# A change to a kernel

A Trainium2 kernel in Tile for eight cores. Each change is traced through the code before it is run; then its result is given, and at the end why.

## The inputs

From the reference program:

~~~python
kernel_name = 'mk_adj_resnorm_d4_adj_r2_63b20f'
~~~

The reference program's inputs, by name, type and shape, before any split over the cores:

~~~text
x: bfloat16 [64, 128, 128]
adj: bfloat16 [64, 128, 128]
L0_gnn_W: bfloat16 [128, 256]
L0_gnn_b: bfloat16 [128]
L1_gnn_W: bfloat16 [128, 128]
L1_gnn_a: bfloat16 [256]
L2_gnn_weight: bfloat16 [128, 128]
L2_gnn_bias: bfloat16 [128]
L3_gnn_W1: bfloat16 [256, 128]
L3_gnn_b1: bfloat16 [128]
L3_gnn_W2: bfloat16 [128, 128]
L3_gnn_b2: bfloat16 [128]
L3_gnn_gamma: bfloat16 [128]
L3_gnn_beta: bfloat16 [128]
~~~

## The kernel

This version passes the check below. Lines that stand in the diff are not repeated here, as marked.

~~~python
from concourse import mybir, bass
from concourse.masks import make_identity
BF = mybir.dt.bfloat16
F32 = mybir.dt.float32
AF = mybir.ActivationFunctionType
# ... lines 6 to 12 stand in the diff
    s = ("core_a", "core_b", "hbm")
    return {"x": (s, None, None), "adj": (s, None, None)}
def kernel(tc, ins, outs):
    nc = tc.nc
    V, S, G, T = nc.vector, nc.scalar, nc.gpsimd, nc.tensor
    out = outs[0]
# ... lines 19 to 32 stand in the diff
            return pp.tile(shape, dt, name="pre", tag="pre")
        S.preload_act_table_set("natural_log_exp_and_others")
        xs = cp.tile([128, NB, 128], BF, name="xs")
        adj = cp.tile([128, NB, 128], BF, name="adj")
        w0 = cp.tile([128, 256], BF, name="w0")
        b0r = cp.tile([1, 128], BF, name="b0r")
        w1 = cp.tile([128, 129], BF, name="w1")
        a_bc = cp.tile([128, 256], BF, name="a_bc")
        w2 = cp.tile([128, 128], BF, name="w2")
        b2l_bc = cp.tile([128, 128], BF, name="b2l_bc")
        w31 = cp.tile([128, 2, 128], BF, name="w31")
        w32 = cp.tile([128, 128], BF, name="w32")
        b31r = cp.tile([1, 128], BF, name="b31r")
        rows = cp.tile([128, 3, 128], BF, name="rows")
        cols = cp.tile([128, 2], BF, name="cols")
        D = nc.sync.dma_start
        def bc(ap, n):
            return ap.unsqueeze(0).broadcast_to([128, n])
        S.dma_start(out=w0[:], in_=ins["L0_gnn_W"][:, :])
        D(out=xs[:, 0:2, :], in_=ins["x"][0:2].rearrange("b n d -> n b d"))
        D(out=adj[:, 0:2, :], in_=ins["adj"][0:2].rearrange("b n d -> n b d"))
        D(out=b0r[:], in_=ins["L0_gnn_b"][:].unsqueeze(0))
        D(out=w1[:, 0:128], in_=ins["L1_gnn_W"][:, :])
        D(out=a_bc[:], in_=bc(ins["L1_gnn_a"][:], 256))
        D(out=w2[:], in_=ins["L2_gnn_weight"][:, :])
        D(out=b2l_bc[:], in_=bc(ins["L2_gnn_bias"][:], 128))
        D(out=xs[:, 2:NB, :], in_=ins["x"][2:NB].rearrange("b n d -> n b d"))
        D(out=adj[:, 2:NB, :], in_=ins["adj"][2:NB].rearrange("b n d -> n b d"))
        D(out=w31[:], in_=ins["L3_gnn_W1"][:, :].rearrange("(t h) k -> h t k", t=2))
        D(out=b31r[:], in_=ins["L3_gnn_b1"][:].unsqueeze(0))
        D(out=w32[:], in_=ins["L3_gnn_W2"][:, :])
        for k, nme in enumerate(["L3_gnn_b2", "L3_gnn_gamma", "L3_gnn_beta"]):
            D(out=rows[:, k, :], in_=bc(ins[nme][:], 128))
        with nc.allow_non_contiguous_dma(reason="bias columns"):
            D(out=cols[:, 0:1], in_=ins["L3_gnn_b1"][:].unsqueeze(1))
            D(out=cols[:, 1:2], in_=ins["L3_gnn_b2"][:].unsqueeze(1))
        ident = cp.tile([128, 128], BF, name="ident")
        make_identity(nc, ident[:])
        ones1 = cp.tile([1, 128], BF, name="ones1")
        V.memset(ones1[:], 1.0)
        onesd = cp.tile([128, 128], BF, name="onesd")
        V.memset(onesd[:], 1.0 / 128)
        epsc = cp.tile([128, 1], F32, name="epsc")
        V.memset(epsc[:], EPS)
        wab = cp.tile([128, 256], BF, name="wab")
        warep = cp.tile([128, 2, 128], BF, name="warep")
        w2c = cp.tile([128, 128], BF, name="w2c")
        w2g = cp.tile([128, 128], BF, name="w2g")
        b2cg = cp.tile([128, 128], BF, name="b2cg")
        b2col = cp.tile([128, 1], F32, name="b2col")
        nb1 = cp.tile([128, 1], F32, name="nb1")
        w2cT = cp.tile([128, 128], BF, name="w2cT")
        deg = cp.tile([128, NB], F32, name="deg")
        rdeg = cp.tile([128, NB], F32, name="rdeg")
        dis = cp.tile([128, NB], F32, name="dis")
        def setup_l0():
            p = psum([128, 2, 128], BF)
            T.transpose(p[:, 0, :], w0[:, 0:128], ident[:])
            T.transpose(p[:, 1, :], w0[:, 128:256], ident[:])
            S.copy(wab[:], p[:].rearrange("p a b -> p (a b)"))
        def setup_l1():
            tmpa = cp.tile([128, 2, 128], F32, name="tmpa")
            V.tensor_tensor(tmpa[:], w1[:, 0:128].unsqueeze(1).broadcast_to([128, 2, 128]),
                            a_bc[:].rearrange("p (t o) -> p t o", t=2), ALU.mult)
            wa = cp.tile([128, 2], F32, name="wa")
            V.reduce_sum(wa[:], tmpa[:], axis=X)
            V.tensor_copy(w1[:, 128:129], wa[:, 1:2])
            V.tensor_copy(warep[:], wa[:].unsqueeze(2).broadcast_to([128, 2, 128]))
        def setup_l3():
            mean2 = cp.tile([128, 2], F32, name="mean2")
            V.reduce_sum(mean2[:, 0:1], w32[:], axis=X)
            V.reduce_sum(mean2[:, 1:2], rows[:, 0, :], axis=X)
            V.tensor_scalar(mean2[:], mean2[:], 1.0 / 128, None, ALU.mult)
            V.tensor_scalar(w2c[:], w32[:], mean2[:, 0:1], None, ALU.subtract)
            V.scalar_tensor_tensor(w2g[:], w32[:], mean2[:, 0:1], rows[:, 1, :], ALU.subtract, ALU.mult)
            V.scalar_tensor_tensor(b2cg[:], rows[:, 0, :], mean2[:, 1:2], rows[:, 1, :], ALU.subtract, ALU.mult)
            V.tensor_scalar(b2col[:], cols[:, 1:2], mean2[:, 1:2], None, ALU.subtract)
            V.tensor_scalar(nb1[:], cols[:, 0:1], -1.0, None, ALU.mult)
            p = psum([128, 128], BF)
            T.transpose(p[:], w2c[:], ident[:])
            S.copy(w2cT[:], p[:])
        def setup_deg(sl):
            n = sl.stop - sl.start
            V.reduce_sum(deg[:, sl], adj[:, sl, :], axis=X)
            V.reciprocal(rdeg[:, sl], deg[:, sl])
        def setup_dis():
            d1 = cp.tile([128, NB], F32, name="d1")
            V.tensor_scalar(d1[:], deg[:], 1.0, None, ALU.add)
            z1 = cp.tile([128, NB], F32, name="z1")
            V.tensor_scalar(z1[:], d1[:], 0.0, None, ALU.is_equal)
            V.tensor_tensor(d1[:], d1[:], z1[:], ALU.add)
            S.activation(d1[:], d1[:], AF.Ln)
            S.activation(d1[:], d1[:], AF.Exp, scale=-0.5)
            V.tensor_scalar(z1[:], z1[:], -1.0, 1.0, ALU.mult, ALU.add)
            V.tensor_tensor(dis[:], d1[:], z1[:], ALU.mult)
        def ln_stats(r):
            st = wp.tile([128, 6], F32, name="st")
            V.bn_stats(st[:], r)
            mv = wp.tile([128, 2], F32, name="mv")
            V.bn_aggr(mv[:], st[:])
            return mv
        def ln_rstd(mv):
            rs = wp.tile([128, 1], F32, name="rs")
            S.activation(rs[:], mv[:, 1:2], AF.Ln, bias=epsc[:, 0:1])
            S.activation(rs[:], rs[:], AF.Exp, scale=-0.5)
            return rs
# ... lines 139 to 323 stand in the diff
            if is_p(c):
                V.tensor_scalar(mts[c][:], mts[c][:], 0.0, None, ALU.max)
                return
            d = st_[c // 8]
            q = c % 8
# ... lines 329 to 335 stand in the diff
            mT = mts[t // 2]
            hh = t % 2
            y = yp.tile([128, 8, 128], F32, name="y")
            T.matmul(y[:, 0:4, :].rearrange("p a b -> p (a b)")[:, 0:WARM], w2c[:], mT[:, hh * 8:hh * 8 + 4, :].rearrange("p a b -> p (a b)")[:, 0:WARM],
                     start=True, stop=True)
            for k in range(2):
                T.matmul(y[:, k * 4:(k + 1) * 4, :].rearrange("p a b -> p (a b)"), w2c[:],
                         mT[:, hh * 8 + k * 4:hh * 8 + (k + 1) * 4, :].rearrange("p a b -> p (a b)"), start=True, stop=True)
            return y
        def sq_half(t, y):
# ... lines 346 to 369 stand in the diff
            ve = d["ve"]
            S.activation(ve[:], ve[:], AF.Ln, bias=epsc[:, 0:1])
            S.activation(ve[:], ve[:], AF.Exp, scale=-0.5)
            w = kp.tile([128, 128], BF, name="w")
            G.tensor_tensor(w[:], ve[:], d["aT"], ALU.mult)
            d["w"] = w
        def f_chunk(f):
# ... lines 377 to 482 stand in the diff
~~~

## The check

Each version is built for the chip and then run in the instruction-level simulator with its race detector on. The run must end, and the outputs must be finite and agree with the reference within bounds. A version can fail by a data race, a semaphore race, a deadlock, NaN or inf, wrong values, a read of memory that it has not written, or a refusal by the build. The simulator fills memory that was never written with NaN and refuses most reads of bytes that still belong to an earlier tile. Tile gives a tile its slot at its first write; tiles of one tag take their slots in the order in which the code first writes them, while other ready work may be reordered; a deadlock over slots is found when the kernel is built.

## Change 1, to the kernel above

~~~diff
--- before.py
+++ after.py
@@ -6,7 +6,7 @@
 ALU = mybir.AluOpType
 X = mybir.AxisListType.X
 NB = 8
-PSET = (1, 3, 5, 7)
+PCH = frozenset(c for c in range(5, 64) if c % 2)
 WARM = 128
 EPS = 1e-5
 def input_shard_spec():
@@ -19,14 +19,14 @@
     from contextlib import ExitStack
     with ExitStack() as es:
         cp = es.enter_context(tc.tile_pool(name="const", bufs=1))
-        wp = es.enter_context(tc.tile_pool(name="work", bufs=3))
-        kp = es.enter_context(tc.tile_pool(name="keep", bufs=5))
+        wp = es.enter_context(tc.tile_pool(name="work", bufs=2))
+        kp = es.enter_context(tc.tile_pool(name="keep", bufs=3))
         bp = es.enter_context(tc.tile_pool(name="big", bufs=3))
-        mp = es.enter_context(tc.tile_pool(name="mt", bufs=5))
+        mp = es.enter_context(tc.tile_pool(name="mt", bufs=6))
         dp = es.enter_context(tc.tile_pool(name="dram", bufs=5, space=bass.MemoryType.DRAM))
         yp = es.enter_context(tc.tile_pool(name="yps", bufs=2, space=bass.MemoryType.PSUM))
         ap = es.enter_context(tc.tile_pool(name="aps", bufs=1, space=bass.MemoryType.PSUM))
-        pp = es.enter_context(tc.tile_pool(name="pps", bufs=2, space=bass.MemoryType.PSUM))
+        pp = es.enter_context(tc.tile_pool(name="pps", bufs=3, space=bass.MemoryType.PSUM))
         E = mybir.EngineType
         es.enter_context(tc.manual_schedule(engines={E.PE, E.Activation, E.DVE, E.Pool}))
         def psum(shape, dt=F32):
@@ -139,185 +139,221 @@
         def ln_apply(outap, r, mv, rs):
             V.tensor_scalar(outap, r, mv[:, 0:1], rs[:, 0:1], ALU.subtract, ALU.mult)
         st_ = {}
-        def prelude(b):
-            x = xs[:, b, :]
-            A = adj[:, b, :]
+        def pair_ln_stats(r, mv):
+            for j in range(2):
+                st = wp.tile([128, 6], F32, name="st")
+                V.bn_stats(st[:], r[:, j, :])
+                V.bn_aggr(mv[:, j, :], st[:])
+        def pair_rstd(mv):
+            rs = wp.tile([128, 2], F32, name="rs2")
+            S.activation(rs[:], mv[:, :, 1], AF.Ln, bias=epsc[:, 0:1])
+            S.activation(rs[:], rs[:], AF.Exp, scale=-0.5)
+            return rs
+        def pair_apply(o, r, mv, rs):
+            for j in range(2):
+                V.tensor_scalar(o[:, j, :], r[:, j, :], mv[:, j, 0:1], rs[:, j:j + 1], ALU.subtract, ALU.mult)
+        def wt(shape, name, dt=BF):
+            return wp.tile(shape, dt, name=name)
+        def kt(shape, name, dt=BF):
+            return kp.tile(shape, dt, name=name)
+        def prelude(pr):
+            b0 = 2 * pr
+            bs = (b0, b0 + 1)
+            x = xs[:, b0:b0 + 2, :]
+            p = psum([128, 2, 2, 128], BF)
+            for j, b in enumerate(bs):
+                T.transpose(p[:, j, 0, :], xs[:, b, :], ident[:])
+                T.transpose(p[:, j, 1, :], adj[:, b, :], ident[:])
+            yield "E"
+            xaT = kt([128, 2, 2, 128], "xaT")
+            S.copy(xaT[:], p[:])
+            yield "P"
+            p = psum([128, 2, 256])
+            for j in range(2):
+                T.matmul(p[:, j, :], xaT[:, j, 0, :], wab[:], start=True, stop=False)
+                T.matmul(p[:, j, 0:128], ones1[:], b0r[:], start=False, stop=True)
+            yield "E"
+            pu = wt([128, 2, 256], "pu")
+            S.copy(pu[:], p[:])
+            yield "P"
+            p = psum([128, 2, 128])
+            for j, b in enumerate(bs):
+                T.matmul(p[:, j, :], adj[:, b, :], pu[:, j, 128:256], start=True, stop=True)
+            yield "E"
+            t = wt([128, 2, 128], "t")
+            for j, b in enumerate(bs):
+                V.scalar_tensor_tensor(t[:, j, :], p[:, j, :], rdeg[:, b:b + 1], pu[:, j, 0:128], ALU.mult, ALU.add)
+            r = wt([128, 2, 128], "r")
+            V.scalar_tensor_tensor(r[:], t[:], 0.0, x, ALU.max, ALU.add)
+            mv = wt([128, 2, 2], "mv2", F32)
+            pair_ln_stats(r, mv)
+            yield "E"
+            rs = pair_rstd(mv)
+            yield "E"
+            x1 = wt([128, 2, 128], "x1")
+            pair_apply(x1, r, mv, rs)
+            yield "P"
             p = psum([128, 2, 128], BF)
-            T.transpose(p[:, 0, :], x, ident[:])
-            T.transpose(p[:, 1, :], A, ident[:])
-            yield 1
-            xaT = kp.tile([128, 2, 128], BF, name="xaT")
-            S.copy(xaT[:], p[:])
-            xT, aT = xaT[:, 0, :], xaT[:, 1, :]
-            yield 1
-            p = psum([128, 256])
-            T.matmul(p[:], xT, wab[:], start=True, stop=False)
-            T.matmul(p[:, 0:128], ones1[:], b0r[:], start=False, stop=True)
-            yield 1
-            pu = wp.tile([128, 256], BF, name="pu")
-            S.copy(pu[:], p[:])
-            yield 1
-            p = psum([128, 128])
-            T.matmul(p[:], A, pu[:, 128:256], start=True, stop=True)
-            yield 1
-            t = wp.tile([128, 128], F32, name="t")
-            V.scalar_tensor_tensor(t[:], p[:], rdeg[:, b:b + 1], pu[:, 0:128], ALU.mult, ALU.add)
-            r = wp.tile([128, 128], F32, name="r")
-            V.scalar_tensor_tensor(r[:], t[:], 0.0, x, ALU.max, ALU.add)
-            mv = ln_stats(r[:])
-            yield 1
-            yield 1
-            rs = ln_rstd(mv)
-            yield 1
-            yield 1
-            x1 = wp.tile([128, 128], BF, name="x1")
-            ln_apply(x1[:], r[:], mv, rs)
-            yield 1
-            p = psum([128, 128], BF)
-            T.transpose(p[:], x1[:], ident[:])
-            yield 1
-            x1T = wp.tile([128, 128], BF, name="x1T")
+            for j in range(2):
+                T.transpose(p[:, j, :], x1[:, j, :], ident[:])
+            yield "E"
+            x1T = wt([128, 2, 128], "x1T")
             S.copy(x1T[:], p[:])
-            yield 1
-            p = psum([128, 385])
-            T.matmul(p[:, 0:128], warep[:, 0, :], x1T[:], start=True, stop=True)
-            T.matmul(p[:, 128:256], warep[:, 1, :], x1T[:], start=True, stop=True)
-            T.matmul(p[:, 256:385], x1T[:], w1[:], start=True, stop=True)
-            yield 1
-            nsm = wp.tile([128, 1], F32, name="nsm")
-            V.reduce_max(nsm[:], p[:, 128:256], axis=X)
-            sm = nsm[:, 0:1]
-            hx = wp.tile([128, 129], BF, name="hx")
-            G.memset(hx[:, 128:129], 1.0)
-            S.copy(hx[:, 0:128], p[:, 256:384])
-            yield 1
-            yield 1
-            pq = wp.tile([128, 2], F32, name="pq")
-            V.tensor_scalar(pq[:, 0:1], p[:, 384:385], sm, None, ALU.subtract)
-            V.tensor_scalar(pq[:, 1:2], pq[:, 0:1], 0.2, None, ALU.mult)
-            ab = wp.tile([128, 2, 128], F32, name="ab")
-            V.tensor_scalar(ab[:, 0, :], p[:, 0:128], sm, 0.0, ALU.add, ALU.min)
-            V.scalar_tensor_tensor(ab[:, 1, :], p[:, 0:128], sm, ab[:, 0, :], ALU.add, ALU.subtract, reverse1=True)
-            yield 1
-            yield 1
+            yield "P"
+            p = psum([128, 2, 2, 128])
+            for j in range(2):
+                T.matmul(p[:, j, 1, :], warep[:, 1, :], x1T[:, j, :], start=True, stop=True)
+                T.matmul(p[:, j, 0, :], warep[:, 0, :], x1T[:, j, :], start=True, stop=True)
+            ph = psum([128, 2, 129])
+            for j in range(2):
+                T.matmul(ph[:, j, :], x1T[:, j, :], w1[:], start=True, stop=True)
+            yield "E"
+            sm = wt([128, 2], "sm", F32)
+            V.reduce_max(sm[:], p[:, :, 1, :], axis=X)
+            s8 = wt([128, 2, 2], "s8", F32)
+            V.tensor_scalar(s8[:, 0, :], sm[:], 0.8, None, ALU.mult)
+            V.tensor_scalar(s8[:, 1, :], sm[:], -0.8, None, ALU.mult)
+            pq = wt([128, 2, 2], "pq", F32)
+            V.tensor_tensor(pq[:, 0, :], ph[:, :, 128], sm[:], ALU.subtract)
+            V.tensor_scalar(pq[:, 1, :], pq[:, 0, :], 0.2, None, ALU.mult)
+            hx = wt([128, 2, 129], "hx")
+            G.memset(hx[:, :, 128:129], 1.0)
+            S.copy(hx[:, :, 0:128], ph[:, :, 0:128])
+            yield "E"
+            AB = wt([128, 2, 2, 128], "AB")
             S.activation(pq[:], pq[:], AF.Exp)
-            AB = wp.tile([128, 2, 128], BF, name="AB")
-            S.activation(AB[:], ab[:], AF.Exp, scale=0.8)
-            yield 1
-            yield 1
-            ET = wp.tile([128, 128], BF, name="ET")
-            t1 = wp.tile([128, 128], BF, name="t1")
-            V.tensor_scalar(t1[:], AB[:, 1, :], pq[:, 1:2], None, ALU.mult)
-            V.scalar_tensor_tensor(ET[:], AB[:, 0, :], pq[:, 0:1], t1[:], ALU.mult, ALU.max)
-            yield 1
-            p = psum([128, 257])
-            T.matmul(p[:, 0:128], aT, hx[:, 0:128], start=True, stop=True)
-            T.matmul(p[:, 128:257], ET[:], hx[:], start=True, stop=True)
-            yield 1
-            aw = wp.tile([128, 128], F32, name="aw")
-            S.copy(aw[:], p[:, 0:128])
-            rd = wp.tile([128, 1], F32, name="rd")
-            V.reciprocal(rd[:], p[:, 256:257])
-            yield 1
-            yield 1
-            o = wp.tile([128, 128], F32, name="o")
-            V.scalar_tensor_tensor(o[:], p[:, 128:256], rd[:, 0:1], aw[:], ALU.mult, ALU.add)
-            r = wp.tile([128, 128], F32, name="r")
-            V.scalar_tensor_tensor(r[:], o[:], 0.2, o[:], ALU.mult, ALU.max)
-            r2 = wp.tile([128, 128], F32, name="r2")
-            V.tensor_tensor(r2[:], r[:], x1[:], ALU.add)
-            mv = ln_stats(r2[:])
-            yield 1
-            yield 1
-            rs = ln_rstd(mv)
-            yield 1
-            yield 1
-            x2 = wp.tile([128, 128], BF, name="x2")
-            ln_apply(x2[:], r2[:], mv, rs)
-            yield 1
-            p = psum([128, 128], BF)
-            T.transpose(p[:], x2[:], ident[:])
-            yield 1
-            x2T = wp.tile([128, 128], BF, name="x2T")
+            for j in range(2):
+                S.activation(AB[:, j, 0, :], p[:, j, 0, :], AF.Exp, scale=0.8, bias=s8[:, 0, j:j + 1])
+                S.activation(AB[:, j, 1, :], p[:, j, 0, :], AF.Exp, scale=-0.8, bias=s8[:, 1, j:j + 1])
+            yield "P"
+            p = psum([128, 2, 128])
+            for j in range(2):
+                T.matmul(p[:, j, :], xaT[:, j, 1, :], hx[:, j, 0:128], start=True, stop=True)
+            yield "E"
+            for j in range(2):
+                for h in range(2):
+                    V.tensor_scalar(AB[:, j, h, :], AB[:, j, h, :], 1.0, pq[:, h, j:j + 1], ALU.min, ALU.mult)
+            ET = wt([128, 2, 128], "ET")
+            V.tensor_tensor(ET[:], AB[:, :, 0, :], AB[:, :, 1, :], ALU.max)
+            aw = wt([128, 2, 128], "aw")
+            S.copy(aw[:], p[:])
+            yield "P"
+            p = psum([128, 2, 129])
+            for j in range(2):
+                T.matmul(p[:, j, :], ET[:, j, :], hx[:, j, :], start=True, stop=True)
+            yield "E"
+            rd = wt([128, 2], "rd", F32)
+            V.reciprocal(rd[:], p[:, :, 128])
+            o = wt([128, 2, 128], "o")
+            for j in range(2):
+                V.scalar_tensor_tensor(o[:, j, :], p[:, j, 0:128], rd[:, j:j + 1], aw[:, j, :], ALU.mult, ALU.add)
+            r1 = wt([128, 2, 128], "r1")
+            V.scalar_tensor_tensor(r1[:], o[:], 0.2, o[:], ALU.mult, ALU.max)
+            r = wt([128, 2, 128], "r")
+            V.tensor_tensor(r[:], r1[:], x1[:], ALU.add)
+            mv = wt([128, 2, 2], "mv2", F32)
+            pair_ln_stats(r, mv)
+            yield "E"
+            rs = pair_rstd(mv)
+            yield "E"
+            x2 = wt([128, 2, 128], "x2")
+            pair_apply(x2, r, mv, rs)
+            yield "P"
+            p = psum([128, 2, 128], BF)
+            for j in range(2):
+                T.transpose(p[:, j, :], x2[:, j, :], ident[:])
+            xb = wt([128, 2, 128], "xb")
+            G.tensor_tensor(xb[:], x2[:], b2l_bc[:].unsqueeze(1).broadcast_to([128, 2, 128]), ALU.add)
+            yield "E"
+            x2T = wt([128, 2, 128], "x2T")
             S.copy(x2T[:], p[:])
-            xb = wp.tile([128, 128], F32, name="xb")
-            G.tensor_tensor(xb[:], x2[:], b2l_bc[:], ALU.add)
-            yield 1
-            p = psum([128, 128])
-            T.matmul(p[:], x2T[:], w2[:], start=True, stop=True)
-            yield 1
-            s = wp.tile([128, 128], BF, name="s")
-            S.activation(s[:], p[:], AF.Copy, scale=dis[:, b:b + 1])
-            yield 1
-            p = psum([128, 128])
-            T.matmul(p[:], aT, s[:], start=True, stop=False)
-            T.matmul(p[:], ident[:], s[:], start=False, stop=True)
-            yield 1
-            r = wp.tile([128, 128], F32, name="r")
-            V.scalar_tensor_tensor(r[:], p[:], dis[:, b:b + 1], xb[:], ALU.mult, ALU.add)
-            mv = ln_stats(r[:])
-            yield 1
-            yield 1
-            rs = ln_rstd(mv)
-            yield 1
-            yield 1
-            x3 = kp.tile([128, 128], BF, name="x3")
-            ln_apply(x3[:], r[:], mv, rs)
-            yield 1
-            p = psum([128, 128], BF)
-            T.transpose(p[:], x3[:], ident[:])
-            yield 1
-            x3T = wp.tile([128, 128], BF, name="x3T")
+            yield "P"
+            p = psum([128, 2, 128])
+            for j in range(2):
+                T.matmul(p[:, j, :], x2T[:, j, :], w2[:], start=True, stop=True)
+            yield "E"
+            s = wt([128, 2, 128], "s")
+            for j, b in enumerate(bs):
+                S.activation(s[:, j, :], p[:, j, :], AF.Copy, scale=dis[:, b:b + 1])
+            yield "P"
+            p = psum([128, 2, 128])
+            for j in range(2):
+                T.matmul(p[:, j, :], xaT[:, j, 1, :], s[:, j, :], start=True, stop=False)
+                T.matmul(p[:, j, :], ident[:], s[:, j, :], start=False, stop=True)
+            yield "E"
+            r = wt([128, 2, 128], "r")
+            for j, b in enumerate(bs):
+                V.scalar_tensor_tensor(r[:, j, :], p[:, j, :], dis[:, b:b + 1], xb[:, j, :], ALU.mult, ALU.add)
+            mv = wt([128, 2, 2], "mv2", F32)
+            pair_ln_stats(r, mv)
+            yield "E"
+            rs = pair_rstd(mv)
+            yield "E"
+            x3 = kt([128, 2, 128], "x3")
+            pair_apply(x3, r, mv, rs)
+            yield "P"
+            p = psum([128, 2, 128], BF)
+            for j in range(2):
+                T.transpose(p[:, j, :], x3[:, j, :], ident[:])
+            yield "E"
+            x3T = wt([128, 2, 128], "x3T")
             S.copy(x3T[:], p[:])
-            yield 1
-            pq = psum([128, 4, 128])
-            p, p2 = pq[:, 0:2, :], pq[:, 2:4, :]
-            T.matmul(p.rearrange("p a b -> p (a b)"), x3T[:], w31[:].rearrange("p a b -> p (a b)"), start=True, stop=False)
-            T.matmul(p[:, 0, :], ones1[:], b31r[:], start=False, stop=True)
-            T.matmul(p2[:, 0, :], w31[:, 0, :], x3T[:], start=True, stop=True)
-            T.matmul(p2[:, 1, :], w31[:, 1, :], x3T[:], start=True, stop=True)
-            yield 1
-            uh = kp.tile([128, 2, 128], BF, name="uh")
-            S.copy(uh[:], p)
-            ud = dp.tile([128, 128], BF, name="ud")
-            D(out=ud[:], in_=uh[:, 0, :])
-            mf = bp.tile([128, 128, 128], BF, name="mf")
-            for h in range(4):
-                D(out=mf[:, h * 32:(h + 1) * 32, :],
-                  in_=ud[h * 32:(h + 1) * 32, :].unsqueeze(0).broadcast_to([128, 32, 128]))
-            nhj = kp.tile([128, 128], BF, name="nhj")
-            G.tensor_scalar(nhj[:], uh[:, 1, :], -1.0, None, ALU.mult)
-            nu = kp.tile([128, 128, 2], BF, name="nu")
-            S.activation(nu[:], p2[:, 0, :].unsqueeze(2).broadcast_to([128, 128, 2]), AF.Identity, scale=-1.0, bias=nb1[:, 0:1])
-            hjT = kp.tile([128, 128], BF, name="hjT")
-            S.copy(hjT[:], p2[:, 1, :])
-            yield 1
-            p = psum([128, 128])
-            T.matmul(p[:], w2c[:], nu[:, :, 0], start=True, stop=True)
-            yield 1
-            cT = wp.tile([128, 128], BF, name="cT")
+            yield "P"
+            p = psum([128, 2, 2, 128])
+            T.matmul(p[:, 0, :, :], w31[:, 0, :], x3T[:], start=True, stop=True)
+            T.matmul(p[:, 1, :, :], w31[:, 1, :], x3T[:], start=True, stop=True)
+            ph = psum([128, 2, 2, 128])
+            for j in range(2):
+                T.matmul(ph[:, j, :, :], x3T[:, j, :], w31[:], start=True, stop=False)
+                T.matmul(ph[:, j, 0, :], ones1[:], b31r[:], start=False, stop=True)
+            yield "E"
+            nu = kt([128, 2, 128, 2], "nu")
+            S.activation(nu[:], p[:, 0, :, :].unsqueeze(3).broadcast_to([128, 2, 128, 2]), AF.Identity, scale=-1.0, bias=nb1[:, 0:1])
+            hjT = kt([128, 2, 128], "hjT")
+            V.tensor_copy(hjT[:], p[:, 1, :, :])
+            uh = kt([128, 2, 2, 128], "uh")
+            S.copy(uh[:], ph[:])
+            ud = dp.tile([128, 2, 128], BF, name="ud")
+            D(out=ud[:], in_=uh[:, :, 0, :])
+            mfs = []
+            for j in range(2):
+                mf = bp.tile([128, 128, 128], BF, name="mf")
+                for h in range(2):
+                    D(out=mf[:, h * 64:(h + 1) * 64, :],
+                      in_=ud[h * 64:(h + 1) * 64, j, :].unsqueeze(0).broadcast_to([128, 64, 128]))
+                mfs.append(mf)
+            nhj = kt([128, 2, 128], "nhj")
+            G.tensor_scalar(nhj[:], uh[:, :, 1, :], -1.0, None, ALU.mult)
+            yield "P"
+            p = psum([128, 2, 128])
+            T.matmul(p[:], w2c[:], nu[:, :, :, 0], start=True, stop=True)
+            yield "E"
+            cT = wt([128, 2, 128], "cT")
             S.activation(cT[:], p[:], AF.Identity, scale=-1.0, bias=b2col[:, 0:1])
-            c2 = kp.tile([128, 128], BF, name="c2")
-            G.tensor_tensor(c2[:], cT[:], cT[:], ALU.mult)
-            for q in PSET:
-                G.memset(c2[:, q * 16:(q + 1) * 16], 0.0)
-            yield 1
-            p = psum([128, 128])
+            c2 = kt([128, 2, 128], "c2")
+            V.tensor_tensor(c2[:], cT[:], cT[:], ALU.mult)
+            for j, b in enumerate(bs):
+                for q in range(8):
+                    if is_p(b * 8 + q):
+                        G.memset(c2[:, j, q * 16:(q + 1) * 16], 0.0)
+            yield "P"
+            p = psum([128, 2, 128])
             T.matmul(p[:], w2cT[:], cT[:], start=True, stop=True)
-            yield 1
-            g2 = kp.tile([128, 128], BF, name="g2")
+            yield "E"
+            g2 = kt([128, 2, 128], "g2")
             S.mul(g2[:], p[:], 2.0 / 128)
-            st_[b] = dict(x3=x3, aT=aT, uh=uh, nhj=nhj, mf=mf, nu=nu, hjT=hjT, c2=c2, g2=g2)
-            yield 1
+            for j, b in enumerate(bs):
+                st_[b] = dict(x3=x3[:, j, :], aT=xaT[:, j, 1, :], hj=uh[:, j, 1, :], nhj=nhj[:, j, :], mf=mfs[j],
+                              nu=nu[:, j, :, :], hjT=hjT[:, j, :], c2=c2[:, j, :], g2=g2[:, j, :])
         mts, sqs = {}, {}
         def is_p(c):
-            return c % 8 in PSET
+            return c in PCH
         def p_chunk(c):
             d = st_[c // 8]
             q = c % 8
             mT = mp.tile([128, 16, 128], BF, name="mT")
             G.tensor_tensor(
-                mT[:], d["hjT"][:].unsqueeze(1).broadcast_to([128, 16, 128]),
+                mT[:], d["hjT"].unsqueeze(1).broadcast_to([128, 16, 128]),
                 d["nu"][:, q * 16:(q + 1) * 16, 0:1].broadcast_to([128, 16, 128]), ALU.subtract)
             mts[c] = mT
         def a_chunk(c):
@@ -329,7 +365,7 @@
             mT = mp.tile([128, 16, 128], BF, name="mT")
             V.tensor_tensor(
                 mT[:].rearrange("p i (j t) -> p i j t", t=2),
-                d["hjT"][:].rearrange("p (j t) -> p j t", t=2).unsqueeze(1).broadcast_to([128, 16, 64, 2]),
+                d["hjT"].rearrange("p (j t) -> p j t", t=2).unsqueeze(1).broadcast_to([128, 16, 64, 2]),
                 d["nu"][:, q * 16:(q + 1) * 16, :].unsqueeze(2).broadcast_to([128, 16, 64, 2]), ALU.max)
             mts[c] = mT
         def b_half(t):
@@ -346,24 +382,23 @@
             sq = mp.tile([128, 8, 128], BF, name="sq")
             S.activation(sq[:], y[:], AF.Square, bias=b2col[:, 0:1] if is_p(t // 2) else 0.0)
             sqs[t] = sq
+        acc = ap.tile([128, 4, 128], F32, name="acc")
         def d_half(t):
             b, hc = divmod(t, 16)
             d = st_[b]
-            if hc == 0:
-                d["var"] = ap.tile([128, 128], F32, name="var")
-                T.matmul(d["var"][:], onesd[:], d["c2"][:], start=True, stop=False)
-            var = d["var"]
+            var = acc[:, b % 2, :]
             mT, sq = mts[t // 2], sqs.pop(t)
+            T.matmul(var[:, hc * 8:hc * 8 + 8], onesd[:], d["c2"][:, hc * 8:hc * 8 + 8], start=True, stop=False)
             for k in range(0 if is_p(t // 2) else 8):
                 i = hc * 8 + k
                 T.matmul(var[:, i:i + 1], mT[:, (t % 2) * 8 + k, :], d["g2"][:, i:i + 1], start=False, stop=False)
             for k in range(8):
                 i = hc * 8 + k
-                T.matmul(var[:, i:i + 1], sq[:, k, :], onesd[:, 0:1], start=False, stop=(i == 127))
+                T.matmul(var[:, i:i + 1], sq[:, k, :], onesd[:, 0:1], start=False, stop=(k == 7))
         def w_1(b):
             d = st_[b]
             ve = wp.tile([128, 128], F32, name="ve")
-            V.tensor_scalar(ve[:], d["var"][:], 0.0, None, ALU.max)
+            V.tensor_scalar(ve[:], acc[:, b % 2, :], 0.0, None, ALU.max)
             d["ve"] = ve
         def w_2(b):
             d = st_[b]
@@ -377,106 +412,108 @@
             d = st_[f // 8]
             q = f % 8
             sl = d["mf"][:, q * 16:(q + 1) * 16, :]
-            V.tensor_tensor(sl, sl, d["nhj"][:].unsqueeze(1).broadcast_to([128, 16, 128]), ALU.max)
+            V.tensor_tensor(sl, sl, d["nhj"].unsqueeze(1).broadcast_to([128, 16, 128]), ALU.max)
         def g_chunk(b, q):
             d = st_[b]
             w, mf = d["w"], d["mf"]
-            if q == 0:
-                d["z"] = ap.tile([128, 128], F32, name="z")
-                T.matmul(d["z"][:], d["uh"][:, 1, :], w[:], start=True, stop=False)
+            z = acc[:, 2 + b % 2, :]
+            T.matmul(z[:, q * 16:(q + 1) * 16], d["hj"], w[:, q * 16:(q + 1) * 16], start=True, stop=False)
             for k in range(16):
                 i = q * 16 + k
-                T.matmul(d["z"][:, i:i + 1], mf[:, i, :], w[:, i:i + 1], start=False, stop=(i == 127))
+                T.matmul(z[:, i:i + 1], mf[:, i, :], w[:, i:i + 1], start=False, stop=(k == 15))
         def final(b, ev, cc):
             d = st_[b]
-            yield 1
             zT = wp.tile([128, 128], BF, name="zT")
-            S.copy(zT[:], d["z"][:])
-            yield 1
+            S.copy(zT[:], acc[:, 2 + b % 2, :])
+            yield "P"
             p = psum([128, 128])
             T.matmul(p[:], zT[:], w2g[:], start=True, stop=False)
             T.matmul(p[:], d["w"][:], b2cg[:], start=False, stop=False)
             T.matmul(p[:], d["aT"], rows[:, 2, :], start=False, stop=True)
-            yield 1
-            r = wp.tile([128, 128], F32, name="r")
-            V.tensor_tensor(r[:], p[:], d["x3"][:], ALU.add)
+            yield "E"
+            r = wp.tile([128, 128], BF, name="rf")
+            V.tensor_tensor(r[:], p[:], d["x3"], ALU.add)
             mv = ln_stats(r[:])
-            yield 1
-            yield 1
+            yield "E"
             rs = ln_rstd(mv)
-            yield 1
-            yield 1
+            yield "E"
             x4 = kp.tile([128, 128], BF, name="x4")
             ln_apply(x4[:], r[:], mv, rs)
             cc.remote_dma_broadcast_einops(ev[:], x4[:], remote_sem=cc.sems[b], repeat="R p f -> S p R f")
             cc.wait_inc(cc.sems[b], 16, acquire=[ev[:]])
-            (D if b % 2 else S.dma_start)(out=out[:, :, :].rearrange("(r b) n d -> b n r d", b=NB)[b], in_=ev[:])
-            yield 1
-        LOOK = 2
-        gens = [prelude(k) for k in range(LOOK)]
-        ph = 0
-        alive = True
+            D(out=out[:, :, :].rearrange("(r b) n d -> b n r d", b=NB)[b], in_=ev[:])
+        class Runner:
+            def __init__(self, gen, kind, at):
+                self.gen, self.kind, self.at, self.steps = gen, kind, at, 0
+            def step(self, kind, t):
+                if self.kind != kind or t < self.at:
+                    return
+                self.steps += 1
+                self.kind = next(self.gen, None)
+                self.at = t + 2 if kind == "P" else (t if self.kind == "P" else t + 1)
+        live = [Runner(prelude(0), "P", 0)]
         setup_l0()
-        while alive:
-            alive = False
-            for gn in gens:
-                if next(gn, None) is not None:
-                    alive = True
-            if ph == 0:
+        n = 0
+        while live[0].kind is not None:
+            for kind in "PE":
+                for rn in live:
+                    if rn.kind == kind:
+                        rn.step(kind, 10 ** 6)
+                        rn.at = 0
+            if n == 0:
                 setup_deg(slice(0, 2))
-            if ph == 3:
                 setup_l1()
-            if ph == 11:
+            if n == 3:
                 setup_deg(slice(2, NB))
                 setup_dis()
-            if ph == 19:
+                live.append(Runner(prelude(1), "P", 0))
+            if n == 8:
                 setup_l3()
-            ph += 1
+            n += 1
+        live = live[1:]
         ftime = {}
         for f in range(64):
-            ftime.setdefault(int(11 + f * 116 / 63), []).append(f)
+            ftime.setdefault(int(13 + f * 114 / 63), []).append(f)
         evs = [cp.tile([128, 8, 128], BF, name=f"ev{b}") for b in range(NB)]
         with tc.collective(replica_groups=[list(range(8))], shared_outs=[e[:] for e in evs], sems=NB) as cc:
-            live = []
-            for c in (0, 1, 2):
+            for c in range(5):
                 if is_p(c):
                     p_chunk(c)
             a_chunk(0)
+            a_chunk(1)
             yb = yp.tile([128, 8, 128], F32, name="y")
             for k in range(16):
                 T.matmul(yb[:, 0:4, :].rearrange("p a b -> p (a b)"), ident[:], xs[:, 0:4, :].rearrange("p a b -> p (a b)"), start=True, stop=True)
             ys = {0: b_half(0)}
             t = 0
-            while t < 16 * NB + 15 or live:
-                nl = []
-                for gn in live:
-                    if next(gn, None) is not None:
-                        nl.append(gn)
-                live = nl
-                if t >= 18 and (t - 18) % 16 == 0 and (t - 18) // 16 < NB:
-                    w_1((t - 18) // 16)
-                if t >= 19 and (t - 19) % 16 == 0 and (t - 19) // 16 < NB:
-                    w_2((t - 19) // 16)
-                if t % 2 == 0 and t // 2 + 3 < 64 and is_p(t // 2 + 3):
-                    p_chunk(t // 2 + 3)
-                if t % 2 == 0 and t // 2 + 1 < 64:
-                    a_chunk(t // 2 + 1)
+            while t < 16 * NB + 20 or live:
+                if t % 2 == 0 and t // 2 + 5 < 64 and is_p(t // 2 + 5):
+                    p_chunk(t // 2 + 5)
+                if t % 2 == 0 and t // 2 + 2 < 64:
+                    a_chunk(t // 2 + 2)
                 if t < 128:
                     sq_half(t, ys.pop(t))
+                for rn in live:
+                    rn.step("E", t)
+                if t >= 20 and (t - 20) % 16 == 0 and (t - 20) // 16 < NB:
+                    w_1((t - 20) // 16)
+                if t >= 21 and (t - 21) % 16 == 0 and (t - 21) // 16 < NB:
+                    w_2((t - 21) // 16)
                 if t + 1 < 128:
                     ys[t + 1] = b_half(t + 1)
-                b, q = divmod(t - 22, 16)
+                b, q = divmod(t - 24, 16)
                 if 0 <= b < NB and q < 8:
                     g_chunk(b, q)
-                if 0 <= t - 2 < 128:
-                    d_half(t - 2)
+                if 0 <= t - 3 < 128:
+                    d_half(t - 3)
                 for f in ftime.get(t, ()):
                     f_chunk(f)
-                if t % 16 == 0 and t // 16 + LOOK < NB:
-                    live.append(prelude(t // 16 + LOOK))
-                if t >= 29 and (t - 29) % 16 == 0 and (t - 29) // 16 < NB:
-                    b = (t - 29) // 16
-                    live.append(final(b, evs[b], cc))
-                for gn in live:
-                    next(gn, None)
+                if t in (14, 46):
+                    live.append(Runner(prelude((t - 14) // 32 + 2), "P", t))
+                if t >= 31 and (t - 31) % 16 == 0 and (t - 31) // 16 < NB:
+                    b = (t - 31) // 16
+                    live.append(Runner(final(b, evs[b], cc), "E", t + 1))
+                for rn in live:
+                    rn.step("P", t)
+                live = [rn for rn in live if rn.kind is not None]
                 t += 1
~~~

### Trace

1. The hunks in order.
 - `PSET` becomes `PCH`, the odd chunks from 5 on.
 - Pools: work 3→2, keep 5→3, mt 5→6, pps 2→3; big stays 3.
 - `prelude` handles two batches per call, with tiles of doubled width, new softmax algebra, and yields marked "P" or "E".
 - `var` and `z` become columns of one PSUM tile `acc`; each `d_half` and `g_chunk` opens its own `start=True`.
 - `final` and the driver use `Runner`; preludes 0 and 1 run up front, 2 and 3 are added at t=14 and t=46.

2. Space. PSUM: y is 4096 B × 2 = 4 banks, `acc` 2048 B = 1, pps 3; total 8 of 8. The largest `psum` tile, `[128, 2, 2, 128]` fp32, is 2048 B, one bank. SBUF: const with evs about 28 KiB, big 96 KiB, mt 6×(4096+2048) = 36 KiB, keep 3×6144 = 18 KiB, work about 22 KiB: near 200 KiB. The Trainium skill (SBUF) gives about 208 usable, so it fits with more than 5 KiB spare.

3. Does one bank for four accumulators lose sums? The Trainium skill (PSUM) says a first matmul clears written bits over the whole bank, not data. `d_half(t)` emits its opener on 8 columns and all its column matmuls together, and `g_chunk` does the same on 16; matmuls complete in program order by the TensorE page. No group is reopened after another's start, so finished columns keep their data. `w_1(0)` at t=20 follows `d_half(15)` at t=18; `var[0]` is rewritten at t=35. `z[0]` is complete at t=31, read at t=32, rewritten at t=56. DVE or ACT against PE in this bank is ordered by Tile's bank tracking.

4. New softmax: old `ab` were min(x,0) and min(-x,0), x = p + sm, then exp at 0.8. New `AB` are exp(±0.8x) with biases ±0.8·sm, then `ALU.min` with 1.0. These are equal. `s8` and `pq` are fp32 scalars written before use; GpSimd operands (`hx`, `xb`, `nhj`, `c2`) are all SBUF.

5. Startup with pps=3: prelude 0 takes two slots at n=6 (`p`, `ph`) while prelude 1, begun at n=4, takes one for its third matmul stage. That is three. At n=18 it is again two plus one. `setup_l3` at n=8 finds the stage's slots released. Producers: `warep` at n=0 before use at n=6; `rdeg` for batches 2 and 3 at n=3 before n=6; `dis` at n=3 before n=13. Work tags with 2 slots: `x1` of pair 0 lives n=4 to 9, pair 1 writes at n=8, the second slot.

6. mT with 6 slots: at t=8 live chunks are 2,3,4,5,7 and new 9, and `a_chunk(6)` needs a seventh tile. Chunk 2 is freed by `d_half(5)` at t=8; ahead of it on PE stands `b_half(9)`, which reads chunk 4, written at t=4. The wait resolves.

7. mf with 3 slots: pair 1 writes batches 2 and 3 at t=4; batch 3 takes batch 0's slot after `g_chunk(0,7)` at t=31. Those are sync DMAs, and `f_chunk(24)` is at t=56. The output DMA of `final(0)`, t=36, stands behind it harmlessly. Pair 2's second mf waits for t=63, pair 3's for t=95; nothing those waits need sits behind them.

8. keep with 3 slots, `xaT`: one tile per pair, so pairs 0, 1, 2 fill the slots and pair 3 takes pair 0's. Who last reads pair 0's? `aT=xaT[:, j, 1, :]` for batch 1 is used by `w_2(1)` at t=37 and by `final(1)`: `T.matmul(p[:], d["aT"], rows[:, 2, :], start=False, stop=True)`. `final(1)` is appended at t=31+16=47 as `Runner(final(...), "E", t + 1)`, so it starts at t=48.

9. Prelude 3 is appended at t=46 and its transposes run in that t's P pass; `self.at = t + 2` gives 48, kind "E". At t=48 the E pass goes through `live` in list order: prelude 2 (still live until t=49), prelude 3, `final(1)`. So ACT gets `S.copy(xaT[:], p[:])` of pair 3 first, then `S.copy(zT[:], acc[:, 2 + b % 2, :])` of `final(1)`. In the P pass PE likewise gets prelude 3's matmuls on the new `xaT` before `final(1)`'s three.

10. Following the waits: the ACT copy into the fourth `xaT` needs pair 0's slot; that is released only after `final(1)`'s matmul with `aT`; that matmul stands on PE behind prelude 3's matmul reading the new `xaT`, and its group opens with `zT`, whose ACT copy stands behind the blocked copy. Both engines are in `tc.manual_schedule(engines={E.PE, E.Activation, E.DVE, E.Pool})`, whose name and use put their order in the code's hands. The cycle closes on ACT and again on PE.

11. Could an earlier slot be free? Pairs 1 and 2 are still needed (`w_2(2)` is at t=53), so only pair 0's can come. Do other keep tags share the fault? Pair 3's `x3` is first written at t=73, while pair 0's `x3` is last read at t=50; `uh` and `nu` of pair 3 come at t=77. `w` of batch b+3 comes at t=69+16b, after `final(b)` at t=32+16b. Only `xaT` is early, since it is the second stage of its prelude.

12. Weighing: space, PSUM groups, algebra, mf and mT close. The `xaT` slot cycle is fixed by the emission order, independent of timing, and would be found at build. The remaining doubt is whether the scheduler may move `final(1)`'s ACT and PE work ahead of the blocked prelude. The forecast is a deadlock over the fourth `xaT`.

Verdict before the run: it deadlocks (chance of passing: 12 in 100).

### Result

The version deadlocked.

~~~text
concourse.bass_interp.DeadlockException: Deadlock detected!
Tile xaT_2095 (needed by I-2096, InstTensorCopy from kernel.py::169) is waiting for a slot of tag 'xaT' (without tag= or offset=, a tile's tag is its name) of pool 'keep' (bufs=3); all of that tag's slots are held by xaT_186, xaT_240, xaT_945.
Tile mT_2201 (needed by I-2202, InstTensorTensor from kernel.py::355) is waiting for a slot of tag 'mT' (without tag= or offset=, a tile's tag is its name) of pool 'mt' (bufs=6); all of that tag's slots are held by mT_1730, mT_1732, mT_1901, mT_1903, mT_2089, mT_2091.
Tile mf_1958 (needed by I-1959, InstDMACopy from kernel.py::322) is waiting for a slot of tag 'mf' (without tag= or offset=, a tile's tag is its name) of pool 'big' (bufs=3); all of that tag's slots are held by mf_1955, mf_637, mf_640.
If the tiles on a line above must be live at the same time, raise bufs= for their tag or give some of them another tag.
Core 0, ins I-2098, InstTensorCopy from kernel.py::427 deadlocked waiting for instruction I-2096, InstTensorCopy from kernel.py::169 to start in instruction I-2098
Core 0, ins I-2103, InstMatmult from kernel.py::391 deadlocked waiting for instruction I-2098, InstTensorCopy from kernel.py::427 to complete in instruction I-2103
Core 0, ins I-2104, InstMatmult from kernel.py::394 deadlocked waiting for instruction I-2098, InstTensorCopy from kernel.py::427 to complete in instruction I-2104
Core 0, ins I-2104, InstMatmult from kernel.py::394 deadlocked waiting for instruction I-2103, InstMatmult from kernel.py::391 to start in instruction I-2104
Core 0, ins I-2105, InstMatmult from kernel.py::394 deadlocked waiting for instruction I-2098, InstTensorCopy from kernel.py::427 to complete in instruction I-2105
Core 0, ins I-2105, InstMatmult from kernel.py::394 deadlocked waiting for instruction I-2103, InstMatmult from kernel.py::391 to start in instruction I-2105
[cut]
~~~

## Trying a fix

Steps 8 to 10 found this. xaT_2095 is pair 3's; I-2096 holds I-2098, the zT copy, on ACT. I-2103, a matmul into acc, also waits for I-2098. A repair must put the fourth xaT copy after final(1)'s aT matmul; starting prelude 3 at t=47 costs no memory.

~~~diff
--- before.py
+++ after.py
@@ -509,5 +509,5 @@
                 for f in ftime.get(t, ()):
                     f_chunk(f)
-                if t in (14, 46):
+                if t in (14, 47):
                     live.append(Runner(prelude((t - 14) // 32 + 2), "P", t))
                 if t >= 31 and (t - 31) % 16 == 0 and (t - 31) // 16 < NB:
~~~

Prelude 3 now transposes at t=47 and copies xaT at t=49; final(1) copies zT and reads aT at t=48, so every release is emitted first. The index (47-14)//32+2 stays 3. At t=48 prelude 2, prelude 3 and final(1) hold one pps slot each: three of three. The mf waits stay on DMAs. The hidden risk is the values or a race in code that the deadlock kept from finishing; passing is more likely than not. Chance of passing: 77 in 100.

The patched version passed the check.

The run confirms that moving prelude 3 from t=46 to t=47 cures the deadlock, and that the three `pps` slots and the `mf` waits suffice in this order; the patched version was not run on a chip. The order named before the run is enough, but a repair need not take that form: what counts is that the release does not wait behind the blocked copy, and a fourth slot for the `xaT` tag would also remove the wait. The words "every release is emitted first" hold for `xaT` but not for `mf`, since the `mf` releases are emitted after the DMAs that wait for them. The change stays whole apart from one t of prelude 3's lead. The margin is thin: `final(1)` reads `aT` at t=48 and the new `xaT` is written at t=49, so another start time needs the same count.

## Why change 1 failed

The rule is that a slot's release must not sit behind the work that wants the slot in the order that `tc.manual_schedule` keeps. It comes from the code and the message.

Before the change five `keep` slots, one `xaT` per batch, protected these lines: prelude k started at t=16k-32, well after `final(k-5)` was appended at 16k-51. With three slots and one tile per pair, the fourth `xaT` depends on where `final(1)` falls.

The `mT` and `mf` lines of the message were followers: the patch changes neither pool, and the run passed.

On a chip. The build stops while the instructions are being ordered, so no program exists and nothing reaches a chip.

The trace in hindsight. Step 1 is loose: prelude 1 only begins up front and ends at t=8 of the main loop, as step 7's t=4 implies. Steps 8 to 10 decided it and hold on the order on ACT. Step 10 placed the PE block at prelude 3's matmul; the message shows PE already stopped earlier, at I-2103, the opener in `d_half`, because the copy into `zT` reads `z`, which lies with `var` in the one bank of `acc`. The step did not mention that.

The failing run settles step 12's doubt: the scheduler did not move `final(1)` ahead. Step 7's `mf` wait appears in the message as `mf_1958`; in the patched version, which leaves `big` at three slots, such waits resolved.

To carry over. When a change cuts a pool's `bufs` under a manual schedule, find for each tag every access of the tile to be evicted, and check that none of them, nor any work they wait for, stands, on any engine, behind the new tile's first write or behind work that waits for that write. A reader emitted later is harmless if nothing in its chain does, as with the `mf` and `mT` waits of steps 6 and 7.
